# Ordering of the GpSimd instructions that build the identity and causal-mask constants in the setup phase

A Trainium2 kernel in raw Bass, reviewed for correctness before it was run.

## The reference

~~~python
import numpy as np
import jax
import jax.numpy as jnp
def _softmax(x, axis=-1):
    return jax.nn.softmax(x, axis=axis)
def _gelu(x):
    return jax.nn.gelu(x, approximate=True)
def _silu(x):
    return jax.nn.silu(x)
def _sigmoid(x):
    return jax.nn.sigmoid(x)
def _layernorm(x, axis=-1, eps=1e-05):
    m = jnp.mean(x, axis=axis, keepdims=True)
    v = jnp.var(x, axis=axis, keepdims=True)
    return (x - m) / jnp.sqrt(v + eps)
def _scatter_add(tgt, idx, src, axis=0):
    return tgt.at[idx].add(src)
def _segment_sum(src, seg, n):
    return jax.ops.segment_sum(src, seg, n)
kernel_name = 'mk_prb_d1_jaxref_r8_0a79ff'
def setup_inputs(seed: int=0):
    np.random.seed(seed)
    _w = jnp.asarray
    def _L0_attn_setup():
        import jax, jax.numpy as jnp
        import numpy as np
        D_MODEL = 128
        N_HEADS = 16
        D_HEAD = 64
        LAMBDA_INIT = 0.8
        key = jax.random.key(seed)
        ks = jax.random.split(key, 6)
        B, S = (2, 256)
        std = 0.02
        x = jax.random.normal(ks[0], (B, S, D_MODEL), dtype=jnp.float32)
        Wq = jax.random.normal(ks[1], (D_MODEL, 2 * N_HEADS * D_HEAD), dtype=jnp.float32) * std
        Wk = jax.random.normal(ks[2], (D_MODEL, 2 * N_HEADS * D_HEAD), dtype=jnp.float32) * std
        Wv = jax.random.normal(ks[3], (D_MODEL, 2 * N_HEADS * D_HEAD), dtype=jnp.float32) * std
        Wo = jax.random.normal(ks[4], (N_HEADS * D_HEAD, D_MODEL), dtype=jnp.float32) * std
        lq1 = jnp.zeros((D_HEAD,), dtype=jnp.float32)
        lk1 = jnp.zeros((D_HEAD,), dtype=jnp.float32)
        lq2 = jnp.zeros((D_HEAD,), dtype=jnp.float32)
        lk2 = jnp.zeros((D_HEAD,), dtype=jnp.float32)
        return {'x': x, 'Wq': Wq, 'Wk': Wk, 'Wv': Wv, 'Wo': Wo, 'lq1': lq1, 'lk1': lk1, 'lq2': lq2, 'lk2': lk2}
    _L0_attn_in = _L0_attn_setup()
    def _L0_ffn_setup():
        import jax, jax.numpy as jnp
        import numpy as np
        T, Z, D_DIM = (8, 256, 128)
        N_EXP, P_SLOT, H = (64, 32, 128)
        LN_EPS = 1e-05
        key = jax.random.key(seed)
        k = jax.random.split(key, 5)
        s = 0.02
        return {'x': jax.random.normal(k[0], (T, Z, D_DIM), dtype=jnp.float32), 'phi_w': jax.random.normal(k[1], (N_EXP * P_SLOT, D_DIM), dtype=jnp.float32) * s, 'phi_b': jax.random.normal(k[2], (N_EXP * P_SLOT,), dtype=jnp.float32) * s, 'expert_w': jax.random.normal(k[3], (N_EXP, D_DIM, H), dtype=jnp.float32) * s, 'expert_b': jax.random.normal(k[4], (N_EXP, H), dtype=jnp.float32) * s}
    _L0_ffn_in = _L0_ffn_setup()
    _d = {'L0_attn_x': _L0_attn_in['x'], 'L0_attn_Wq': _L0_attn_in['Wq'], 'L0_attn_Wk': _L0_attn_in['Wk'], 'L0_attn_Wv': _L0_attn_in['Wv'], 'L0_attn_Wo': _L0_attn_in['Wo'], 'L0_attn_lq1': _L0_attn_in['lq1'], 'L0_attn_lk1': _L0_attn_in['lk1'], 'L0_attn_lq2': _L0_attn_in['lq2'], 'L0_attn_lk2': _L0_attn_in['lk2'], 'L0_ffn_phi_w': _L0_ffn_in['phi_w'], 'L0_ffn_phi_b': _L0_ffn_in['phi_b'], 'L0_ffn_expert_w': _L0_ffn_in['expert_w'], 'L0_ffn_expert_b': _L0_ffn_in['expert_b']}
    _x0 = _d['L0_attn_x']
    _d['L0_attn_x'] = jax.random.normal(jax.random.fold_in(jax.random.key(seed), 1), (16, 256, 128), dtype=_x0.dtype)
    del _x0
    return _d
def reference(L0_attn_x, L0_attn_Wq, L0_attn_Wk, L0_attn_Wv, L0_attn_Wo, L0_attn_lq1, L0_attn_lk1, L0_attn_lq2, L0_attn_lk2, L0_ffn_phi_w, L0_ffn_phi_b, L0_ffn_expert_w, L0_ffn_expert_b):
    def _L0_attn_ref(x, Wq, Wk, Wv, Wo, lq1, lk1, lq2, lk2):
        import jax, jax.numpy as jnp
        import numpy as np
        D_MODEL = 128
        N_HEADS = 16
        D_HEAD = 64
        LAMBDA_INIT = 0.8
        B, S, D = x.shape
        h, dh = (N_HEADS, D_HEAD)
        q = (x @ Wq).reshape(B, S, 2, h, dh)
        k = (x @ Wk).reshape(B, S, 2, h, dh)
        v = (x @ Wv).reshape(B, S, 2, h, dh)
        q1, q2 = (q[:, :, 0], q[:, :, 1])
        k1, k2 = (k[:, :, 0], k[:, :, 1])
        v1, v2 = (v[:, :, 0], v[:, :, 1])
        scale = 1.0 / jnp.sqrt(jnp.asarray(dh, dtype=x.dtype))
        lam = jnp.exp(jnp.dot(lq1, lk1)) - jnp.exp(jnp.dot(lq2, lk2)) + LAMBDA_INIT
        causal = jnp.tril(jnp.ones((S, S), dtype=bool))
        neg_inf = jnp.asarray(-1e+30, dtype=x.dtype)
        s1 = jnp.einsum('bshd,bthd->bhst', q1, k1) * scale
        s2 = jnp.einsum('bshd,bthd->bhst', q2, k2) * scale
        s1 = jnp.where(causal, s1, neg_inf)
        s2 = jnp.where(causal, s2, neg_inf)
        a1 = jax.nn.softmax(s1, axis=-1)
        a2 = jax.nn.softmax(s2, axis=-1)
        o = jnp.einsum('bhst,bthd->bshd', a1, v1) - lam * jnp.einsum('bhst,bthd->bshd', a2, v2)
        o = o.reshape(B, S, h * dh) * (1.0 - LAMBDA_INIT)
        return o @ Wo
    def _L0_ffn_ref(x, phi_w, phi_b, expert_w, expert_b):
        import jax, jax.numpy as jnp
        import numpy as np
        T, Z, D_DIM = (8, 256, 128)
        N_EXP, P_SLOT, H = (64, 32, 128)
        LN_EPS = 1e-05
        t, z, d = x.shape
        n = expert_w.shape[0]
        p = phi_w.shape[0] // n
        logits = (jnp.einsum('tzd,ed->tze', x, phi_w) + phi_b).reshape(t, z, n, p)
        D = jax.nn.softmax(logits, axis=3)
        C = jax.nn.softmax(logits, axis=2)
        X_tilde = jnp.einsum('tznp,tzd->npd', D, x)
        X_tilde = jnp.clip(X_tilde, -33000.0, 65000.0)
        mu = jnp.mean(X_tilde, axis=-1, keepdims=True)
        var = jnp.mean(jnp.square(X_tilde - mu), axis=-1, keepdims=True)
        X_tilde = (X_tilde - mu) * jax.lax.rsqrt(var + LN_EPS)
        X_tilde = jnp.tanh(X_tilde)
        Y_tilde = jnp.einsum('npd,ndH->npH', X_tilde, expert_w) + expert_b[:, None, :]
        Y = jnp.einsum('tznp,npH->tzH', C, Y_tilde)
        return Y
    x = L0_attn_x
    xn = _layernorm(x, axis=-1)
    x = x + _L0_attn_ref(xn, L0_attn_Wq, L0_attn_Wk, L0_attn_Wv, L0_attn_Wo, L0_attn_lq1, L0_attn_lk1, L0_attn_lq2, L0_attn_lk2) + _L0_ffn_ref(xn, L0_ffn_phi_w, L0_ffn_phi_b, L0_ffn_expert_w, L0_ffn_expert_b)
    return x
_drawn_inputs = setup_inputs
def setup_inputs(seed=0):
    import zlib
    import numpy as np
    out = dict(_drawn_inputs(seed))
    spreads = {'L0_attn_lq1': (0.0, 2.0),
     'L0_attn_lk1': (0.0, 2.0),
     'L0_attn_lq2': (0.0, 0.8),
     'L0_attn_lk2': (0.0, 0.8)}
    factors = {'L0_attn_Wq': 8.0,
     'L0_attn_Wk': 8.0,
     'L0_attn_Wv': 8.0,
     'L0_attn_Wo': 8.0,
     'L0_ffn_phi_b': 64.0,
     'L0_ffn_phi_w': 8.0,
     'L0_ffn_expert_w': 8.0,
     'L0_ffn_expert_b': 55.394}
    for name, (base, spread) in spreads.items():
        noise = np.random.default_rng([zlib.crc32(name.encode()), seed]).standard_normal(out[name].shape)
        drawn = base * np.exp(spread * noise) if base else spread * noise
        out[name] = jnp.asarray(drawn.astype(out[name].dtype))
    for name, factor in factors.items():
        out[name] = (out[name] * factor).astype(out[name].dtype)
    return out
~~~

## The kernel before

This version failed with a data race:

~~~text
RaceCondition: Serialization hazard (Pool instruction with Q7 core 4 reading SBUF partitions 64-79 then Pool instruction with Q7 core 0 reading SBUF partitions 64-79): the earlier instruction is Pool instruction #10 and engine Pool is only synchronized with Pool instructions through #7 when the current instruction issues; two Q7 cores both reading, or both writing, the same 16 SBUF partitions at the same time can corrupt data and hang the Pool engine (seen on trn2 hardware). Make the Pool engine wait for the earlier instruction's completion before it issues the current one.
Earlier instruction:
I-81 :  PL TensorScalarAffineSelect out=[dt.bfloat16@identb_set:[[128, 128], [1, 128]]] in=[R[Pool_val_1065353216_82], dt.bfloat16@identb_set:[[128, 128], [1, 128]]] base=0 pattern=[[-1, 128]] channel_multiplier=1 compare_op=AluOpType.not_equal fill_value=nan  update:S[s_const]++1
Current instruction:
I-90 :  PL TensorScalarAffineSelect out=[dt.bfloat16@mask_set+65536:[[1024, 64], [1, 512]]] in=[R[Pool_val_-246811958_91], dt.bfloat16@mask_set+65536:[[1024, 64], [1, 512]]] base=0 pattern=[[0, 4], [-1, 128]] channel_multiplier=1 compare_op=AluOpType.is_ge fill_value=nan  update:S[s_const]++1
~~~

Parts that the change does not touch are left out, as marked.

~~~python
from contextlib import ExitStack
import numpy as np
import concourse.bass as bass
from concourse import mybir
from concourse.alu_op_type import AluOpType as ALU
F32 = mybir.dt.float32
F32R = mybir.dt.float32r
BF16 = mybir.dt.bfloat16
ACT = mybir.ActivationFunctionType
AX = mybir.AxisListType
P = 128
NB, S, D = 16, 256, 128
NT = NB * S
NTT = NT // P
DH = 64
NH = 16
NHH = 2 * NH
G = 4
NG = NHH // G
GV = G * DH
NPAIR = NB // 2
PT = 2 * S
NU = NG * NPAIR
NV = 2 * NU
NE, NP_, NS_ = 64, 32, 2048
NST = NS_ // P
BK = 512
EB = BK // NP_
LAMBDA_INIT = 0.8
OUT_SCALE = 1.0 - LAMBDA_INIT
SCORE_SCALE = DH ** -0.5
EPS = 1e-5
MASKED = -1e30
ITER = NTT
def wait(eng, sem, value):
    if value > 0:
        eng.wait_ge(sem, value)
def live(i, n):
    return 0 <= i < n
def f32(ap):
    return ap.bitcast(F32)
def product3(pe, out, w_hi, w_lo, m_hi, m_lo, start=True, stop=True):
    pe.matmul(out, w_hi, m_hi, start=start, stop=False, skip_group_check=True)
    pe.matmul(out, w_hi, m_lo, start=False, stop=False, skip_group_check=True)
    return pe.matmul(out, w_lo, m_hi, start=False, stop=stop, skip_group_check=True)
def group_view(w, g):
    return w.rearrange("p (s k r e d) -> k e p s r d", s=2, r=2, e=2, d=DH)[g // 2, g % 2]
def load_projections(eng, env, g):
    raw = env["a_raw"][:].rearrange("p (n s r d) -> p n s r d", n=2, s=2, r=2)
    for n, name in enumerate(("wq", "wk")):
        eng.dma_start(raw[:, n], group_view(env[name], g)).then_inc(env["a_raw_in"], 16)
def load_values(eng, env, g):
    eng.dma_start(env["v_raw"][:].rearrange("p (s r d) -> p s r d", s=2, r=2),
                  group_view(env["wv"], g)).then_inc(env["v_raw_in"], 16)
def load_output(eng, env, g):
    rows = env["wo"].rearrange("(k h r d) m -> k r h d m", h=2, r=2, d=DH)[g // 2, g % 2]
    for h in range(2):
        eng.dma_start(env["wo_raw"][h * DH:(h + 1) * DH, :], rows[h]).then_inc(env["wo_raw_in"], 16)
def value_halves(env):
    for n, scale in enumerate((OUT_SCALE, env["neg_lam"][:])):
        cols = slice(n * P, (n + 1) * P)
        yield scale, env["v_raw"][:, cols], [w[:, cols] for w in env["v_w"]]
def projections_high(nc, act, env, g):
    act.wait_ge(env["a_raw_in"], 32 * (g + 1))
    nc.scalar.activation(env["a_w"][0][:], env["a_raw"][:], ACT.Copy).then_inc(env["a_hi"], 1)
def projections_low(nc, dve, env, g):
    dve.wait_ge(env["a_hi"], g + 1)
    nc.vector.tensor_tensor(env["a_w"][1][:], env["a_raw"][:], f32(env["a_w"][0][:]), ALU.subtract
                            ).then_inc(env["a_lo"], 1)
def values_high(nc, act, env, g):
    act.wait_ge(env["v_raw_in"], 16 * (g + 1))
    for scale, src, dst in value_halves(env):
        nc.scalar.activation(dst[0], src, ACT.Identity, scale=scale).then_inc(env["v_hi"], 1)
def values_low(nc, dve, env, g):
    for n, (scale, src, dst) in enumerate(value_halves(env)):
        dve.wait_ge(env["v_hi"], 2 * g + n + 1)
        nc.vector.scalar_tensor_tensor(out=dst[1], in0=src, scalar=scale, in1=f32(dst[0]), op0=ALU.mult,
                                       op1=ALU.subtract).then_inc(env["v_lo"], 1)
def output_high(nc, act, env, g):
    act.wait_ge(env["wo_raw_in"], 32 * (g + 1))
    nc.scalar.activation(env["wo_w"][0][:], env["wo_raw"][:], ACT.Copy).then_inc(env["wo_hi"], 1)
def output_low(nc, dve, env, g):
    dve.wait_ge(env["wo_hi"], g + 1)
    nc.vector.tensor_tensor(env["wo_w"][1][:], env["wo_raw"][:], f32(env["wo_w"][0][:]), ALU.subtract
                            ).then_inc(env["wo_lo"], 1)
def setup_phase(nc, env):
    NBANK = 6
    with ExitStack() as ctx:
        def sb(name, shape, dt=F32):
            return ctx.enter_context(nc.sbuf_tensor(name, shape, dt))
        def sem(name):
            return ctx.enter_context(nc.semaphore(name))
        phi_w = sb("phi_w", [P, NST, D])
        lqk = sb("lqk", [P, 4, DH])
        lprod = sb("lprod", [P, 2, DH])
        ldot = sb("ldot", [P, 2])
        lexp = sb("lexp", [P, 2])
        lam = sb("lam", [P, 1])
        stats = sb("stats", [P, NTT, 6])
        mv = sb("mv", [P, NTT, 2])
        var = sb("var", [P, NTT])
        root = sb("root", [P, NTT])
        rstd = sb("rstd", [P, NTT])
        quot = sb("quot", [P, NTT])
        shift = sb("shift", [P, NTT])
        ps = ctx.enter_context(nc.psum_tensor("ps_setup", [P, NBANK, BK], F32))
        x_loaded = [sem(f"x_loaded{c}") for c in range(4)]
        loaded = {n: sem("loaded_" + n) for n in ("phi", "l")}
        s_const = sem("s_const")
        job_done = sem("job_done")
        hi_out = sem("hi_out")
        lo_out = sem("lo_out")
        ln_step = sem("ln_step")
        var_root = sem("var_root")
        xn_dve, xn_act = sem("xn_dve"), sem("xn_act")
        lam_step = sem("lam_step")
        lam_exp = sem("lam_exp")
        ident, identb, mask = env["ident"], env["identb"], env["mask"]
        xT, phiT, x_sb, neg_lam = env["xT"], env["phiT"], env["xn"], env["neg_lam"]
        x_tiles = env["x"].rearrange("(t p) d -> p t d", p=P)
        QT = NTT // 4
        N_DVE = 5
        jobs = [("phi", i) for i in range(4)] + [("x", i) for i in range(8)]
        def parts(kind, i):
            return [t[:, i * BK:(i + 1) * BK] for t in (phiT if kind == "phi" else xT)]
        block = ctx.enter_context(nc.Block())
        @block.sync
        def _(sp):
            for c in (0, 2):
                sp.dma_start(x_sb[:, c * QT:(c + 1) * QT, :], x_tiles[:, c * QT:(c + 1) * QT, :]
                             ).then_inc(x_loaded[c], 16)
            for i, v in enumerate(("lq1", "lk1", "lq2", "lk2")):
                sp.dma_start(lqk[:, i, :], env[v].partition_broadcast(P)).then_inc(loaded["l"], 16)
            sp.dma_start(phi_w[:], env["phi_w"].rearrange("(t p) d -> p t d", p=P)).then_inc(loaded["phi"], 16)
            load_output(sp, env, 0)
            sp.dma_start(env["bias"][:], env["phi_b"].partition_broadcast(P)).then_inc(env["bias_in"], 16)
            for q in range(2):
                sp.wait_ge(hi_out, 4 + q + 1)
                sp.wait_ge(lo_out, 4 + q + 1)
                for h in range(2):
                    sp.dma_start(f32(env["xs"][q][h][:]), f32(xT[h][:, q * PT:(q + 1) * PT])
                                 ).then_inc(env["xs_in"][q], 16)
                if q == 0:
                    for h in range(2):
                        sp.dma_start(f32(env["fx"][h][:]), f32(xT[h][:, 0:P])).then_inc(env["fx_in"], 16)
        @block.gpsimd
        def _(pool):
            for t in (ident, identb):
                nc.gpsimd.memset(t[:], 0.0).then_inc(s_const, 1)
            nc.gpsimd.memset(mask[:], 0.0).then_inc(s_const, 1)
            pool.wait_ge(s_const, 3)
            for t in (ident, identb):
                nc.gpsimd.affine_select(out=t[:], in_=t[:], compare_op=ALU.not_equal, fill=1.0, base=0,
                                        pattern=[[-1, P]], channel_multiplier=1).then_inc(s_const, 1)
            for r in range(2):
                for half in range(2):
                    part = mask[r * DH:(r + 1) * DH, half]
                    nc.gpsimd.affine_select(out=part, in_=part, compare_op=ALU.is_ge, fill=MASKED, base=half * DH,
                                            pattern=[[0, G], [-1, P]], channel_multiplier=1).then_inc(s_const, 1)
            nc.gpsimd.memset(env["o_acc"][:], 0.0)
            nc.gpsimd.memset(env["xt_acc"][:], 0.0)
        @block.scalar
        def _(act):
            for c in (1, 3):
                act.dma_start(x_sb[:, c * QT:(c + 1) * QT, :], x_tiles[:, c * QT:(c + 1) * QT, :]
                              ).then_inc(x_loaded[c], 16)
            load_projections(act, env, 0)
            load_values(act, env, 0)
            def take_hi(n):
                act.wait_ge(job_done, n + 1)
                nc.scalar.activation(parts(*jobs[n])[0], ps[:, n % NBANK, :], ACT.Copy).then_inc(hi_out, 1)
            act.wait_ge(ln_step, 1)
            nc.scalar.activation(root[:], var[:], ACT.Sqrt).then_inc(var_root, 1)
            act.wait_ge(lam_step, 2)
            nc.scalar.activation(lexp[:], ldot[:], ACT.Exp).then_inc(lam_exp, 1)
            for n in range(4):
                take_hi(n)
            projections_high(nc, act, env, 0)
            act.wait_ge(ln_step, 7)
            for t in range(4 * N_DVE, NTT):
                ins = nc.scalar.activation(x_sb[:, t, :], x_sb[:, t, :], ACT.Identity, bias=shift[:, t:t + 1],
                                           scale=rstd[:, t:t + 1])
                if t % 4 == 3:
                    ins.then_inc(xn_act, 1)
            for n in range(4, len(jobs)):
                take_hi(n)
            act.wait_ge(lam_step, 4)
            values_high(nc, act, env, 0)
            output_high(nc, act, env, 0)
        @block.vector
        def _(dve):
            for half in range(2):
                tiles = range(half * NTT // 2, (half + 1) * NTT // 2)
                for t in tiles:
                    if t % QT == 0:
                        dve.wait_ge(x_loaded[t // QT], 16)
                    nc.vector.bn_stats(stats[:, t, :], x_sb[:, t, :])
                dve.drain()
                for t in tiles:
                    nc.vector.bn_aggr(mv[:, t, :], stats[:, t, :])
            dve.drain()
            nc.vector.tensor_scalar(var[:], mv[:, :, 1], EPS, None, ALU.add).then_inc(ln_step, 1)
            dve.wait_ge(loaded["l"], 64)
            nc.vector.tensor_tensor(lprod[:], lqk[:, 0:4:2, :], lqk[:, 1:4:2, :], ALU.mult).then_inc(lam_step, 1)
            dve.wait_ge(lam_step, 1)
            nc.vector.tensor_reduce(ldot[:], lprod[:], AX.X, ALU.add).then_inc(lam_step, 1)
            dve.wait_ge(var_root, 1)
            nc.vector.reciprocal(quot[:], root[:]).then_inc(ln_step, 1)
            dve.wait_ge(ln_step, 2)
            nc.vector.tensor_tensor(quot[:], quot[:], var[:], ALU.mult).then_inc(ln_step, 1)
            dve.wait_ge(ln_step, 3)
            nc.vector.tensor_tensor(quot[:], quot[:], root[:], ALU.add).then_inc(ln_step, 1)
            dve.wait_ge(ln_step, 4)
            nc.vector.tensor_scalar(quot[:], quot[:], 0.5, None, ALU.mult).then_inc(ln_step, 1)
            dve.wait_ge(ln_step, 5)
            nc.vector.reciprocal(rstd[:], quot[:]).then_inc(ln_step, 1)
            dve.wait_ge(ln_step, 6)
            nc.vector.scalar_tensor_tensor(out=shift[:], in0=mv[:, :, 0], scalar=-1.0, in1=rstd[:], op0=ALU.mult,
                                           op1=ALU.mult).then_inc(ln_step, 1)
            for t in range(4 * N_DVE):
                ins = nc.vector.tensor_scalar(x_sb[:, t, :], x_sb[:, t, :], mv[:, t, 0:1], rstd[:, t:t + 1],
                                              ALU.subtract, ALU.mult)
                if t % 4 == 3:
                    ins.then_inc(xn_dve, 1)
            def take_lo(n):
                hi, lo = parts(*jobs[n])
                dve.wait_ge(hi_out, n + 1)
                nc.vector.tensor_tensor(lo, ps[:, n % NBANK, :], f32(hi), ALU.subtract).then_inc(lo_out, 1)
            for n in range(4):
                take_lo(n)
            projections_low(nc, dve, env, 0)
            dve.wait_ge(lam_exp, 1)
            nc.vector.tensor_tensor(lam[:], lexp[:, 0:1], lexp[:, 1:2], ALU.subtract).then_inc(lam_step, 1)
            dve.wait_ge(lam_step, 3)
            nc.vector.tensor_scalar(neg_lam[:], lam[:], LAMBDA_INIT, -OUT_SCALE, ALU.add, ALU.mult).then_inc(lam_step, 1)
            for n in range(4, len(jobs)):
                take_lo(n)
            values_low(nc, dve, env, 0)
            output_low(nc, dve, env, 0)
        @block.tensor
        def _(pe):
            pe.wait_ge(s_const, 9)
            for n, (kind, i) in enumerate(jobs):
                if n >= NBANK:
                    pe.wait_ge(hi_out, n - NBANK + 1)
                    pe.wait_ge(lo_out, n - NBANK + 1)
                if kind == "phi" and i == 0:
                    pe.wait_ge(loaded["phi"], 16)
                if kind == "x":
                    if i < N_DVE:
                        pe.wait_ge(xn_dve, i + 1)
                    else:
                        pe.wait_ge(xn_act, i - N_DVE + 1)
                for j in range(4):
                    src = phi_w if kind == "phi" else x_sb
                    mm = pe.transpose(ps[:, n % NBANK, j * P:(j + 1) * P], src[:, 4 * i + j, :], ident[:])
                mm.then_inc(job_done, 1)
def main_phase(nc, env):
    with ExitStack() as ctx:
        def sb(name, shape, dt=F32):
            return ctx.enter_context(nc.sbuf_tensor(name, shape, dt))
        def psum(name, banks):
            return ctx.enter_context(nc.psum_tensor(name, [P, banks, BK], F32))
        def sem(name):
            return ctx.enter_context(nc.semaphore(name))
        o_t = [sb(f"o_t{h}", [P, PT], F32R) for h in range(2)]
        qk = [sb(f"qk{q}", [P, 4, PT]) for q in range(2)]
        v_sb = [sb(f"v_sb{q}", [P, 4, GV]) for q in range(2)]
        e0 = [sb(f"e0{q}", [P, G, P]) for q in range(2)]
        e1 = [sb(f"e1{q}", [P, G, S]) for q in range(2)]
        pT = sb("pT", [P, 3, BK])
        neg_max = sb("neg_max", [P, 2, 2 * G])
        total = sb("total", [P, 2, 2 * G])
        inv = sb("inv", [P, 2, 2 * G])
        fxn = sb("fxn", [P, D])
        logit = sb("logit", [P, 2 * NS_])
        disp = sb("disp", [P, 2 * NS_])
        gmax = sb("gmax", [P, 4, EB])
        dsum = sb("dsum", [P, 4, EB])
        dinv = sb("dinv", [P, 4, EB])
        m_run = sb("m_run", [P, BK])
        c_run = sb("c_run", [P, BK])
        ps_tu, ps_s, ps_t, ps_o = psum("ps_tu", 2), psum("ps_s", 3), psum("ps_t", 2), psum("ps_o", 1)
        xs_in, fx_in, bias_in = env["xs_in"], env["fx_in"], env["bias_in"]
        fxn_in = sem("fxn_in")
        qk_mm, v_mm, lg_mm, xt_mm, t_mm, av_mm, wo_mm = (
            sem(n) for n in ("qk_mm", "v_mm", "lg_mm", "xt_mm", "t_mm", "av_mm", "wo_mm"))
        s_mm = [sem(f"s_mm{k}") for k in range(3)]
        odd_half = sem("odd_half")
        qk_dve, qk_act, v_out, lg_out, xt_out, t_out, o_hi, o_lo, wo_out = (
            sem(n) for n in ("qk_dve", "qk_act", "v_out", "lg_out", "xt_out", "t_out", "o_hi", "o_lo", "wo_out"))
        max_done, exp_done, inv_done, norm_done = (sem(n) for n in ("max_done", "exp_done", "inv_done", "norm_done"))
        g_done, d_sub, d_exp, d_sum, d_inv, d_norm = (
            sem(n) for n in ("g_done", "d_sub", "d_exp", "d_sum", "d_inv", "d_norm"))
        m_bank, m_done, c_sub, c_exp, c_bank, c_sum = (
            sem(n) for n in ("m_bank", "m_done", "c_sub", "c_exp", "c_bank", "c_sum"))
        BANKS = (dict(v0=0, v1=1, wo=0, lg=1, xt=0),
                 dict(p0=1, p1=0, p2=1, p3=0, lg=1, xt=0),
                 dict(v0=1, v1=0, wo=1, lg=0, xt=1),
                 dict(p0=0, p1=1, p2=0, p3=1, lg=0, xt=1))
        c_stored = [[sem(f"c_stored{r}{j}") for j in range(4)] for r in range(2)]
        SB = (1, 2, 0)
        def slot_of(i):
            return 2 * (i % 2) + i // 2
        def bank_of(buf, t, j):
            return buf[:, (t % 2) * NS_ + j * BK:(t % 2) * NS_ + (j + 1) * BK]
        def by_expert(ap):
            return ap.rearrange("p (e s) -> p e s", s=NP_)
        def back(it, j, n):
            return it + (j - n) // 4, (j - n) % 4
        ident, identb, mask = env["ident"], env["identb"], env["mask"]
        xT, phiT, o_acc, xt_acc = env["xT"], env["phiT"], env["o_acc"], env["xt_acc"]
        m_all, c_all = env["m_all"], env["c_all"]
        x_sb, xs, a_w, v_w, wo_w = env["xn"], env["xs"], env["a_w"], env["v_w"], env["wo_w"]
        fx, bias, c_dram = env["fx"], env["bias"], env["c_dram"]
        PER = NPAIR // 2
        block = ctx.enter_context(nc.Block())
        def run(step):
            for it in range(ITER + 2):
                for j in range(4):
                    step(it, j, it // PER, it % PER)
        @block.sync
        def _(sp):
            def load_xs(unit, q, pair):
                if not live(unit, NU):
                    return
                wait(sp, v_mm, 2 * (unit - 1))
                for h in range(2):
                    sp.dma_start(f32(xs[q][h][:]), f32(xT[h][:, pair * PT:(pair + 1) * PT])).then_inc(xs_in[q], 16)
            def load_tile(it):
                if live(it, NTT):
                    wait(sp, xt_mm, 4 * it)
                    wait(sp, lg_mm, 4 * (it + 1))
                if live(it + 1, NTT):
                    for h in range(2):
                        sp.dma_start(f32(fx[h][:]), f32(xT[h][:, (it + 1) * P:(it + 2) * P])).then_inc(fx_in, 16)
                if live(it, NTT):
                    sp.dma_start(fxn[:], x_sb[:, it, :]
                                 ).then_inc(fxn_in, 16)
            def store_weights(t, j):
                if live(t, NTT):
                    sp.wait_ge(c_exp, 4 * t + j + 1)
                    sp.dma_start(c_dram[t, j], bank_of(logit, t, j)).then_inc(c_stored[t % 2][j], 16)
            def iteration(it, kk, g):
                load_xs(2 * it + 2, 0, (2 * kk + 2) % NPAIR)
                store_weights(*back(it, 0, 6))
                store_weights(*back(it, 1, 6))
                if live(g + 1, NG):
                    if kk == 0:
                        sp.wait_ge(env["a_lo"], g + 1)
                        load_projections(sp, env, g + 1)
                        sp.wait_ge(env["v_lo"], 2 * (g + 1))
                        load_values(sp, env, g + 1)
                    if kk == 1:
                        sp.wait_ge(env["wo_lo"], g + 1)
                        load_output(sp, env, g + 1)
                load_xs(2 * it + 3, 1, (2 * kk + 3) % NPAIR)
# ... lines 358 to 368 left out
        def _(pe):
# ... lines 370 to 390 left out
            def scores(v, j, unit):
                b, q = j % 2, (j // 2) % 2
                if b == 0:
                    pe.wait_ge(qk_dve, 2 * (unit + 1))
                    pe.wait_ge(qk_act, 2 * (unit + 1))
                for k, r, half in ((1, 0, 0), (2, 1, 0), (1, 0, 1), (2, 1, 1), (0, 1, 0), (0, 1, 1)):
                    if half == 0:
                        wait(pe, exp_done, 3 * (v - 1) + SB.index(k) + 1)
                    heads, rows, here = G if k == 0 else 2, slice(r * DH, (r + 1) * DH), slice(half * DH, (half + 1) * DH)
                    masked = ps_s[here, k, :].rearrange("p (h t) -> p h t", h=heads)
                    if k > 0:
                        masked = masked[:, :, P:S]
                    pe.matmul(masked, identb[rows, rows], mask[rows, half, 0:heads, :], start=True, stop=False,
                              skip_group_check=True)
                def head(i, tile):
# ... lines 406 to 451 left out
            def project(unit, q, g, i, b):
# ... lines 453 to 457 left out
                product3(pe, out, a_w[0][:, i * P:(i + 1) * P], a_w[1][:, i * P:(i + 1) * P],
                         xs[q][0][:], xs[q][1][:]).then_inc(qk_mm, 1)
            def make_v(unit, q, g, half, b):
                if half == 0:
                    pe.wait_ge(env["v_hi"], 2 * (g + 1))
                    pe.wait_ge(env["v_lo"], 2 * (g + 1))
                out = take_bank(b, v_out, 2 * unit + half + 1)
                for i in range(2):
                    w = slice((2 * half + i) * P, (2 * half + i + 1) * P)
                    mm = product3(pe, out[:, i * GV:(i + 1) * GV], xs[q][0][:, w], xs[q][1][:, w], v_w[0][:], v_w[1][:])
                mm.then_inc(v_mm, 1)
# ... lines 469 to 515 left out
        def _(act):
# ... lines 517 to 521 left out
            def softmax_exp(v, j):
# ... lines 523 to 525 left out
                for n, k in enumerate(SB):
# ... lines 527 to 534 left out
                    ins.then_inc(exp_done, 1)
            def take_v(unit, j, half):
                if live(unit, NU):
                    act.wait_ge(v_mm, 2 * unit + half + 1)
                    wait(act, av_mm, 2 * (unit - 1))
                    nc.scalar.activation(v_sb[(j // 2) % 2][:, 2 * half:2 * half + 2, :],
                                         ps_tu[:, BANKS[j][f"v{half}"], :].rearrange("p (t n) -> p t n", t=2),
                                         ACT.Copy).then_inc(v_out, 1)
            def take_keys(unit, q, i, b):
# ... lines 544 to 709 left out
        @block.gpsimd
        def _(pool):
            def step(it, j, g, kk):
                v = 4 * it + j
                t, jj = back(it, j, 1)
                if live(t, NTT):
                    pool.wait_ge(g_done, 4 * t + jj + 1)
                    wait(pool, xt_mm, 4 * (t - 2) + jj + 1)
                    nc.gpsimd.tensor_tensor(by_expert(bank_of(disp, t, jj)), by_expert(bank_of(logit, t, jj)),
                                            gmax[:, jj, :].unsqueeze(2).to_broadcast([P, EB, NP_]),
                                            ALU.subtract).then_inc(d_sub, 1)
                if live(v - 1, NV):
                    q = (j + 1) % 2
                    pool.wait_ge(inv_done, v)
                    nc.gpsimd.tensor_tensor(e0[q][:], e0[q][:], inv[:, q, 0:G].unsqueeze(2)
                                            .to_broadcast([P, G, P]), ALU.mult)
# ... lines 726 to 728 left out
                if live(t, NTT) and jj > 0:
                    pool.wait_ge(c_exp, 4 * t + jj + 1)
                    wait(pool, c_bank, 3 * t + jj - 1)
                    wait(pool, c_sum, t)
                    so_far = bank_of(logit, t, 0) if jj == 1 else c_run[:]
                    nc.gpsimd.tensor_tensor(c_run[:], so_far, bank_of(logit, t, jj), ALU.add).then_inc(c_bank, 1)
                t, jj = back(it, j, 2)
                if live(t, NTT):
                    pool.wait_ge(d_inv, 4 * t + jj + 1)
                    bank = by_expert(bank_of(disp, t, jj))
                    nc.gpsimd.tensor_tensor(bank, bank, dinv[:, jj, :].unsqueeze(2).to_broadcast([P, EB, NP_]),
                                            ALU.mult).then_inc(d_norm, 1)
                t, jj = back(it, j, 5)
                if live(t, NTT):
                    pool.wait_ge(m_done, t + 1)
                    bank = by_expert(bank_of(logit, t, jj))
                    nc.gpsimd.tensor_tensor(bank, bank, m_all[:, t % 2 * NP_:(t % 2 + 1) * NP_].unsqueeze(1)
                                            .to_broadcast([P, EB, NP_]), ALU.subtract).then_inc(c_sub, 1)
            run(step)
def experts_phase(nc, env):
    with ExitStack() as ctx:
        def sb(name, shape, dt=F32):
            return ctx.enter_context(nc.sbuf_tensor(name, shape, dt))
        def sem(name):
            return ctx.enter_context(nc.semaphore(name))
# ... lines 754 to 761 left out
        ps = ctx.enter_context(nc.psum_tensor("ps_e", [P, 8, BK], F32))
# ... lines 763 to 769 left out
        NQ = NST // 4
        NL = NTT // 4
        NDVE = NST // 2
# ... lines 773 to 811 left out
        @block.gpsimd
        def _(pool):
            pool.wait_ge(inv_done, 1)
            nc.gpsimd.tensor_copy(c_inv[:, :, 1, :], c_inv[:, :, 0, :]).then_inc(inv_copies, 1)
        @block.vector
# ... lines 817 to 898 left out
def combine_phase(nc, env):
    with ExitStack() as ctx:
        def sb(name, shape, dt=F32):
            return ctx.enter_context(nc.sbuf_tensor(name, shape, dt))
        def psum(name, banks):
            return ctx.enter_context(nc.psum_tensor(name, [P, banks, BK], F32))
        def sem(name):
            return ctx.enter_context(nc.semaphore(name))
        RL = 4
        R = 6
        LAG = 4
        NC = NST * NPAIR
# ... lines 911 to 923 left out
        NB_ = len(c_back)
# ... lines 925 to 945 left out
        @block.gpsimd
        def _(pool):
            for n in range(NC):
                if n % 4 < 3:
                    pool.wait_ge(c_high, n + 1)
                    wait(pool, y_mm, n - R + 1)
                    nc.gpsimd.tensor_tensor(c_lo[:, n % R, :], cT[:, n % R, :], f32(c_hi[:, n % R, :]),
                                            ALU.subtract).then_inc(low_pool, 1)
# ... lines 954 to 1028 left out
def shared_buffers(nc, ctx, env):
    def sb(name, shape, dt=F32):
        return ctx.enter_context(nc.sbuf_tensor(name, shape, dt))
# ... lines 1032 to 1044 left out
def build(nc, x, wq, wk, wv, wo, lq1, lk1, lq2, lk2, phi_w, phi_b, expert_w, expert_b, out):
    with ExitStack() as ctx:
        def sb(name, shape, dt=F32):
            return ctx.enter_context(nc.sbuf_tensor(name, shape, dt))
# ... lines 1049 to 1051 left out
        def sem(name):
            return ctx.enter_context(nc.semaphore(name))
# ... lines 1054 to 1057 left out
        env["c_dram"] = nc.dram_tensor("c_scratch", [NTT, 4, P, BK], F32, kind="Internal").ap()
# ... lines 1059 to 1075 left out
_INS = ["L0_attn_x", "L0_attn_Wq", "L0_attn_Wk", "L0_attn_Wv", "L0_attn_Wo", "L0_attn_lq1", "L0_attn_lk1",
        "L0_attn_lq2", "L0_attn_lk2", "L0_ffn_phi_w", "L0_ffn_phi_b", "L0_ffn_expert_w", "L0_ffn_expert_b"]
def kernel(**inputs):
# ... lines 1079 to 1082 left out
    for name in _INS:
        a = np.ascontiguousarray(inputs[name])
        arrays[f"in_{name}"] = a
        args.append(nc.dram_tensor(f"in_{name}", a.shape, mybir.dt.from_np(a.dtype), kind="ExternalInput").ap())
    out = nc.dram_tensor("out_dram", (NB, S, D), F32, kind="ExternalOutput").ap()
# ... lines 1088 to 1091 left out
~~~

## The change

The setup phase builds two identity matrices and a causal mask on GpSimd, then zeroes the two accumulators used by the main phase. The mask is filled in four pieces of 64 partitions, two at partitions 0-63 and two at 64-127. The race detector had reported that a piece starting at partition 64 is served by other Q7 cores than the full-height instructions before it. The change makes GpSimd wait on `s_const` before each piece, so that every earlier counted instruction has completed when the piece issues.

~~~diff
--- before.py
+++ after.py
@@ -153,8 +153,9 @@
                 nc.gpsimd.affine_select(out=t[:], in_=t[:], compare_op=ALU.not_equal, fill=1.0, base=0,
                                         pattern=[[-1, P]], channel_multiplier=1).then_inc(s_const, 1)
             for r in range(2):
                 for half in range(2):
+                    pool.wait_ge(s_const, 5 + 2 * r + half)
                     part = mask[r * DH:(r + 1) * DH, half]
                     nc.gpsimd.affine_select(out=part, in_=part, compare_op=ALU.is_ge, fill=MASKED, base=half * DH,
                                             pattern=[[0, G], [-1, P]], channel_multiplier=1).then_inc(s_const, 1)
             nc.gpsimd.memset(env["o_acc"][:], 0.0)
~~~

## The check

The check is the build for the chip, then a run in the instruction-level simulator with its race detector on. The run must end, and the outputs must be finite and agree with the reference within bounds. The ways it can end:

A. it passes
B. a data race: two accesses to the same memory (SBUF, PSUM or DRAM) that nothing orders, a PSUM bank conflict among them
C. a semaphore race: a wait that different increments can meet, or an increment or clear that is not ordered with a wait and can change what the wait sees
D. deadlock or hang: instructions wait on each other for ever, whether the build finds the cycle, the simulator stops, or the run times out
E. NaN or inf turns up in an output or on the way
F. wrong values: finite, but they differ from the reference by more than the check allows
G. a read of memory that was never written or still holds another tile's data, or an access out of bounds
H. the build refuses the kernel: no space, an operand or instruction that the hardware rules do not allow, or a check of the builder such as low-precision accumulation
I. the chip stops the program with an error

## The review, before the run

**The rule at stake.** The earlier report gives the core assignment. A 128-partition instruction uses core 4 for partitions 64-79, while a 64-partition instruction starting at partition 64 uses core 0 for them. It flags two cores "both reading, or both writing" the same 16 partitions. The tensors need not match: the reported pair was `identb_set` and `mask_set`. The Trainium skill's GPSIMD Engine Reference says that consecutive Pool instructions are not a barrier between cores.

**Counts on `s_const`.**
- The three memsets bring it to 3, and `pool.wait_ge(s_const, 3)` covers all of them.
- The two identity selects bring it to 5.
- The loop waits for 5, 6, 7, 8 and its selects raise it to 6, 7, 8, 9.
- Each wait equals every increment issued so far, so no subset of increments can meet it early and none can hang.
- PE's `pe.wait_ge(s_const, 9)` is still the total. There is no semaphore race or deadlock here.

**Selects inside the loop.**
- r=0, half=0 and 1: partitions 0-63 on cores 0-3, the same cores as in full-height instructions. Safe even without the wait.
- r=1, half=0: waits for 7, so both identity selects and both r=0 pieces are complete. The reported pair is closed.
- r=1, half=1: waits for 8 and has the same core map as its predecessor. Safe.

**After the loop.** The next lines are `nc.gpsimd.memset(env["o_acc"][:], 0.0)` and `nc.gpsimd.memset(env["xt_acc"][:], 0.0)`. No wait precedes them.
- When the first one issues, Pool has last waited for `s_const` 8. The r=1, half=1 select, which brings the count to 9, may still be running.
- That select has core 0 writing partitions 64-79, core 1 writing 80-95, core 2 writing 96-111 and core 3 writing 112-127.
- The allocation of `o_acc` is among the omitted lines. As an accumulator of 128-row results it should span all 128 partitions, which gives core 4 partitions 64-79 and cores 5-7 the rest.
- Cores 4-7 have no partitions to process in the 64-partition select, so they can begin the memset while cores 0-3 are still writing 64-127.
- Both sides write the same 16-partition groups from different cores. This is the "both writing" half of the rule, with the map reversed: core 0 then core 4.

That the memset touches another tensor does not help, as the first report shows. That it reads nothing does not help either, since write against write is named. The later `wait_ge(s_const, 9)` is on PE and does not hold Pool. The old version stopped at the r=1, half=0 select, before these memsets issued, so its report could not show them. A `pool.wait_ge(s_const, 9)` after the loop would close it.

**Other places.**
- Mask contents: the row is 2×4×128 = 1024 bf16 elements, as in the report. The condition `half*64 + p - t >= 0` gives the causal triangle. Safe.
- `MASKED = -1e30` is finite in bf16, so the mask pass brings in no inf.
- PE reads `ident` only after all nine increments. Safe.
- The visible Pool work in later phases uses full-height tiles, so the core map does not change there.
- Shapes, dtypes and operands are unchanged and the old version built, so a build refusal is unlikely.
- The omitted numerics are untouched and come after this point in time.

**Least trust:** the passage from the last `affine_select` at partition 64 to the full-height `memset` of `o_acc`. The only way out is a detector that exempts memset, or an `o_acc` that does not reach partitions 64-127. Neither is supported by what is shown.

A 8%, B 87%, C 1%, D 1%, E 0.5%, F 1%, G 0.5%, H 0.5%, I 0.5%.

Forecast: B.

## The result

The version failed with a data race.

~~~text
RaceCondition: Serialization hazard (Pool instruction with Q7 core 0 writing SBUF partitions 64-79 then Pool instruction with Q7 core 4 writing SBUF partitions 64-79): the earlier instruction is Pool instruction #14 and engine Pool is only synchronized with Pool instructions through #13 when the current instruction issues; two Q7 cores both reading, or both writing, the same 16 SBUF partitions at the same time can corrupt data and hang the Pool engine (seen on trn2 hardware). Make the Pool engine wait for the earlier instruction's completion before it issues the current one.
Earlier instruction:
I-97 :  PL TensorScalarAffineSelect out=[dt.bfloat16@mask_set+66048:[[1024, 64], [1, 512]]] in=[R[Pool_val_-246811958_98], dt.bfloat16@mask_set+66048:[[1024, 64], [1, 512]]] base=64 pattern=[[0, 4], [-1, 128]] channel_multiplier=1 compare_op=AluOpType.is_ge fill_value=nan  update:S[s_const]++1
Current instruction:
I-100 :  PL Memset out=[dt.float32@o_acc_set:[[4096, 128], [1, 4096]]] mode=Const constant=0 
~~~

## The repair

A later version passed the same check. Against the failing version:

~~~diff
--- before.py
+++ after.py
@@ -152,18 +152,19 @@
             for t in (ident, identb):
                 nc.gpsimd.affine_select(out=t[:], in_=t[:], compare_op=ALU.not_equal, fill=1.0, base=0,
                                         pattern=[[-1, P]], channel_multiplier=1).then_inc(s_const, 1)
             for r in range(2):
                 for half in range(2):
                     pool.wait_ge(s_const, 5 + 2 * r + half)
                     part = mask[r * DH:(r + 1) * DH, half]
                     nc.gpsimd.affine_select(out=part, in_=part, compare_op=ALU.is_ge, fill=MASKED, base=half * DH,
                                             pattern=[[0, G], [-1, P]], channel_multiplier=1).then_inc(s_const, 1)
+            pool.wait_ge(s_const, 9)
             nc.gpsimd.memset(env["o_acc"][:], 0.0)
             nc.gpsimd.memset(env["xt_acc"][:], 0.0)
         @block.scalar
         def _(act):
             for c in (1, 3):
                 act.dma_start(x_sb[:, c * QT:(c + 1) * QT, :], x_tiles[:, c * QT:(c + 1) * QT, :]
                               ).then_inc(x_loaded[c], 16)
             load_projections(act, env, 0)
             load_values(act, env, 0)
~~~

## Why

The fault is a missing Pool wait between the last mask select and the first accumulator memset. The lines are the end of the `for r` / `for half` loop and `nc.gpsimd.memset(env["o_acc"][:], 0.0)` directly after it.

**Which instructions the message names.** The earlier one, I-97, writes `mask_set+66048` with `base=64`. A mask row is 1024 elements, so 66048 = 64·1024 + 512: partition 64, second half. `base=half * DH` is 64 only for `half = 1`. This is the last trip, r=1, half=1. The current one, I-100, writes `o_acc_set:[[4096, 128], [1, 4096]]`, which is all 128 partitions.

**The count.** `s_const` gets 3 from the memsets, 2 from the identity selects and 4 from the mask selects, 9 in all. The last wait on Pool comes before the fourth mask select and asks for 5 + 2·1 + 1 = 8. Eight covers everything up to r=1, half=0, which matches "only synchronized with Pool instructions through #13". The ninth increment belongs to r=1, half=1, #14. The only visible wait for 9 is `pe.wait_ge(s_const, 9)`, which holds PE and not Pool.

**The order of events.** I-97 has 64 partitions and starts at 64. The tool gives core 0 its partitions 64-79. In the full-height memset, core 4 has partitions 64-79. Nothing makes Pool wait for I-97, so the two cores can write that 16-partition group at the same time. The tensors differ and no byte is shared. The rule concerns the group of partitions, not addresses.

**What the change did achieve.** The previous report was core 4 against core 0, from the `identb` select to the r=1, half=0 select. The waits added in the loop closed it (the wait for 5 already covers the `identb` select), and the detector moved on to the way back from half-height to full-height work. The core map changes twice in this block: entering the selects at partition 64 and leaving them. Only the entry was guarded.

**The repair.** The one added line is `pool.wait_ge(s_const, 9)` after the loop. Nine is every increment issued on Pool so far, so I-97 has completed when the `o_acc` memset issues. This is a cure: it adds the completion wait that the message asks for, and the version with it passed the whole check. The memset of `xt_acc` has no wait of its own before it, and that version passed.

**What has nothing to do with this report.** The loop's wait line is unchanged by the repair and did not cause the failure. Not all four of its waits were forced. In the version before, both r=0 selects issued with no wait after the identity selects, and the first hazard reported was at r=1, half=0. Whether a single wait before the r=1 pieces plus the final one would pass is not run. The values written, the mask pattern and the PE side play no part.

**Not settled.** No run shows whether the values would have come out wrong in this version, because the detector stopped it. The tool's rule for assigning cores to a 64-partition instruction is seen only through the two messages.

## On a chip

It can do harm on a chip: the tool message says that two Q7 cores writing the same 16 partitions at once "can corrupt data and hang the Pool engine (seen on trn2 hardware)". The Trainium skill's GPSIMD Engine Reference supports the premise that consecutive Pool instructions do not hold the cores back for each other. How often this particular pair would collide is not shown.

## The review in hindsight

The forecast was right, and for the right pair of instructions. The deciding step was to go on past the loop: "When the first one issues, Pool has last waited for `s_const` 8." From there the review worked out that r=1, half=1 was still open. It then reversed the core map of the earlier report, core 0 first and core 4 after.

Two further steps mattered. It noted that the tensors need not match, since the first report already paired `identb_set` with `mask_set`. It also noted that the earlier run stopped before the memsets, so that report could not have shown this hazard.

The height of `o_acc` was an inference from its role and was marked as one; the message confirms 128 partitions. The proposed `pool.wait_ge(s_const, 9)` is the line the repair adds. No real flaw stands out.

## What to carry to other kernels

When GpSimd instructions change their start partition or height, check both the change into the new shape and the change back, because the core that serves a given 16 partitions may differ on each side. A wait placed before each instruction of a loop leaves the last instruction of that loop uncovered; compare the last Pool wait with the total number of increments before the next Pool instruction. Different tensors give no protection under this rule, and a wait on another engine does not by itself make Pool wait. A detector that stops at its first report says nothing about the instructions after it.
